# A change to a kernel

A Trainium2 kernel in raw Bass. Each change is traced through the code before it is run; then its result is given, and at the end why.

## The inputs

The reference program's inputs, by name, type and shape:

~~~text
x: float32 [8, 256, 1024]
ctx_4096: float32 [8, 256, 1024]
L0_attn_q_weight: float32 [1024, 1024]
L0_attn_q_scale: float32 [1024]
L0_attn_k_weight: float32 [256, 1024]
L0_attn_k_scale: float32 [256]
L0_attn_v_weight: float32 [256, 1024]
L0_attn_v_scale: float32 [256]
L0_attn_o_weight: float32 [1024, 1024]
L0_attn_o_scale: float32 [1024]
L0_xattn_Wq_d: float32 [1024, 128]
L0_xattn_W_qk: float32 [128, 1024]
L0_xattn_Wkv_d: float32 [1024, 64]
L0_xattn_Wv_u: float32 [64, 1024]
L0_ffn_U1: float32 [1024, 256]
L0_ffn_V1: float32 [256, 5504]
L0_ffn_U2: float32 [2752, 256]
L0_ffn_V2: float32 [256, 1024]
L0_ffn_b1: float32 [5504]
L0_ffn_b2: float32 [1024]
~~~

## The kernel

This version passes the check below. Parts that the changes do not touch are left out, as marked.

~~~python
from contextlib import ExitStack
import concourse.bass as bass
from concourse import mybir
F32 = mybir.dt.float32
F32R = mybir.dt.float32r
F16 = mybir.dt.float16
ALU = mybir.AluOpType
ACT = mybir.ActivationFunctionType
AX = mybir.AxisListType
BATCH, SEQ, D = 8, 256, 1024
P = 128
TOK = BATCH * SEQ
KB = D // P
GT = 512
NG = TOK // GT
TILES = GT // P
GB = GT // SEQ
QT = SEQ // P
HEADS, KV_HEADS = 32, 8
HD = D // HEADS
REP = HEADS // KV_HEADS
KVD = KV_HEADS * HD
KT = KVD // P
UH = GB * REP
HP = REP // 2
SUB = 3 * HD
XH, XD = 16, 64
XPAIRS = XH // 2
LQ = 128
XUH = GB * 2
INTER, RANK = 2752, 256
RB = RANK // P
FB = (INTER + P - 1) // P
FLAST = INTER - (FB - 1) * P
CB = 4
CHUNKS = (FB + CB - 1) // CB
LN_EPS = 1e-5
SIGN_EPS = 1e-8
PASSES = ((0, 0), (0, 1), (1, 0))
AHEAD = 3
LEAD = 2 * UH
Q_STACKS = 4
GROUP_HEADS = KV_HEADS * UH
SELF_UNITS = NG * KV_HEADS
SELF_HEADS = SELF_UNITS * UH
ON_SCALAR = (1, 3, 5, 7)
PT_RING, FOLD_RING = 8, 4
QB, VB, OB = KB, KB + KT, KB + 2 * KT
NSC = OB + KB
def attention_order(first, heads, side, lead):
    order = []
    for n in range(AHEAD):
        order.append(("score", first + n))
    order.append(("exp", first))
    for piece in lead:
        order += piece
    rest, finish = [], []
    for n in range(heads + 1):
        if n + AHEAD < heads:
            order.append(("score", first + n + AHEAD))
        if n < heads:
            order.append(("flip", first + n))
            if n + 1 < heads:
                order.append(("exp", first + n + 1))
            order.append(("evac", first + n))
        order += rest
        rest = []
        for piece in side.get(n, []):
            order.append(piece[0])
            rest += piece[1:]
        if finish:
            order += finish.pop(0)
        if n >= 1:
            m = n - 1
            if m % 2 == 1:
                order.append(("values", (first + m) // 2))
            if m % XUH == XUH - 1:
                unit = (first + m) // XUH
                order.append(("xend", unit))
                finish += [[("xcopy", unit)], [("xfin", unit), ("xfin_out", unit)]]
    late = rest
    for f in finish:
        late = late + f
    return order, late
def self_order():
    order = [("scales",), ("scales_out",)]
    turn = lambda ph, g, m, h: [("turn", ph, g, m, h), ("split", ph, g, m, h)]
    flip_sign = lambda i: [("sturn", i), ("sevac", i)]
    signs = lambda i: [("abs", i), ("sign", i)]
    first = [QB, QB + 1, 0, VB, VB + 1, 1, 2]
    order += [("wload", QB), ("load", "x", 0, 0), ("wload", QB + 1), ("load", "x", 0, 1), ("wload", 0)]
    loads = [("load", "x", 0, 2), ("wload", VB), ("load", "x", 0, 3), ("wload", VB + 1), ("wload", 1), ("wload", 2),
             ("wload", 3), ("wload", 4)]
    items = []
    for j in range(TILES):
        items.append((signs(first[j]), flip_sign(first[j])))
        norms = [0, 1] if j == 0 else [j + 1] if j + 1 < TILES else []
        items.append(([("norm", "x", 0, m) for m in norms], turn("x", 0, j, 0) + turn("x", 0, j, 1)))
    for i in first[TILES:]:
        items.append((signs(i), flip_sign(i)))
    load_at = {0: 1, 1: 1, 4: 1, 5: 1, 6: 1, 8: 1, 9: 1, 10: 1}
    for k in range(len(items) + 1):
        if k < len(items):
            order += items[k][0]
        if k:
            order += items[k - 1][1]
        for _ in range(load_at.get(k, 0)):
            order.append(loads.pop(0))
    order += [("ones",)] + signs(3) + loads + [("wload", 5)]
    q_parts = lambda g, tq: [[("q", g, tq, c)] + ([("q_out", g, tq)] if c == KB - 1 else []) for c in range(KB)]
    key = lambda g, kt: [("k", g, kt), ("k_out", g, kt)]
    value = lambda g, i: [("v", g, i), ("v_out", g, i)]
    o_parts = lambda g, i: [[("o", g, i, 0)], [("o", g, i, 1), ("o_out", g, i)]]
    top = lambda U: [("top", U), ("top_out", U)]
    score = lambda g, i: ("pre", g * GROUP_HEADS + i)
    order += key(0, 0)
    for part in q_parts(0, 0):
        order += part
    order += [("row_v", 0), ("row_v_out", 0)] + value(0, 0) + value(0, 1)
    for c, part in enumerate(q_parts(0, 1)):
        order += part + [score(0, c)]
    order += flip_sign(3) + key(0, 1) + top(0) + signs(4) + [("wload", OB)]
    for c, part in enumerate(q_parts(0, 2)):
        order += part + [score(0, UH + c)]
    for part in q_parts(0, 3):
        order += part
    order += flip_sign(4)
    for g in range(NG):
        side = {}
        def put(i, *piece, side=side):
            side.setdefault(i, []).extend(piece)
        if g:
            for i in range(2 * TILES - 4, 2 * TILES):
                for part in o_parts(g - 1, i):
                    put(2 * (i - 4), *part)
        for tq in range(4, KB):
            for c, part in enumerate(q_parts(g, tq)):
                put((tq - 4) * UH + 2 + c, *part)
        if g == 0:
            for tq, at in ((5, 1), (6, 9), (7, 17)):
                put(at, *signs(tq))
                put(at + 4, *flip_sign(tq))
                if tq < 7:
                    put(at + 1, ("wload", tq + 1))
            for i, at in enumerate((3, 13, 21, 41, 44, 48, 52, 56)):
                put(at, ("abs", OB + i))
                put(at + 1, ("sign", OB + i))
                put(at + 3, *flip_sign(OB + i))
            for i, at in ((1, 6), (2, 14), (3, 36), (4, 38), (5, 42), (6, 46), (7, 49)):
                put(at, ("wload", OB + i))
        if g + 1 < NG:
            for m, at in enumerate((7, 15, 23, 31) if g else (15, 20, 24, 31)):
                put(at, ("load", "x", g + 1, m))
                put(at + 5, ("norm", "x", g + 1, m))
            for m in range(TILES):
                for h in range(2):
                    put(34 + 2 * m + h, *turn("x", g + 1, m, h))
            chunks = [part for tq in range(3) for part in q_parts(g + 1, tq)]
            for c, part in enumerate(chunks):
                put(43 + c * 21 // len(chunks), *part)
        put(55, ("o_load", g, 0))
        put(57, ("o_load", g, 1))
        late = []
        for i in range(GROUP_HEADS + 8):
            step = []
            if i < GROUP_HEADS:
                step.append(("tile", g * GROUP_HEADS + i))
            if i + LEAD < GROUP_HEADS:
                step.append(score(g, i + LEAD))
            if i % UH == 1 and i // UH + 1 < KV_HEADS:
                step += top(g * KV_HEADS + i // UH + 1)
            step += side.get(i, [])
            s = (g * GROUP_HEADS + i - 5) // 4
            if i >= 5 and (i - 5) % 4 == 0 and i - 5 < GROUP_HEADS + 4:
                if i >= 9:
                    step += [("sums", s - 1)] + ([("finish", (s - 1) // GB)] if (s - 1) % GB else [])
                if i - 5 < GROUP_HEADS:
                    step += [("mix", s)] + ([("mix_out", s // GB)] if s % GB else [])
            if i < GROUP_HEADS:
                order += step
            elif step:
                late.append(step)
        if g == 0:
            order += [("row_o", 0), ("row_o_out", 0), ("row_o", 1), ("row_o_out", 1)]
        if g + 1 < NG:
            n = g + 1
            order += key(n, 0) + late[0] + key(n, 1) + late[1] + value(n, 0) + value(n, 1)
            stream = [part for i in range(4) for part in o_parts(g, i)]
            for c in range(UH):
                order += [score(n, 2 * c), score(n, 2 * c + 1)] + stream[c]
                if c == 3:
                    order += top(n * KV_HEADS) + [("o_load", g, 2)]
            order.append(("o_load", g, 3))
            for part in q_parts(n, 3):
                order += part
        else:
            for step in late:
                order += step
            for i in range(2 * TILES):
                for part in o_parts(g, i):
                    order += part
                if i in (1, 3):
                    order.append(("o_load", g, i // 2 + 2))
                if i < 3:
                    order.append(("load", "y", 0, i))
                elif i < 6:
                    order.append(("norm", "y", 0, i - 3))
    return order
def cross_order():
    tile = lambda g, t: ("y", g, t) if t < TILES else ("c", g, t - TILES)
    load = lambda g, t: ("load", *tile(g, t))
    turn = lambda g, t, h: [("turn", *tile(g, t), h), ("split", *tile(g, t), h)]
    whole = lambda *piece: [piece, (piece[0] + "_out", *piece[1:])]
    order = []
    for i, t in enumerate((0, 1, 2, 4, 5, 3, 6, 7)):
        order += turn(0, t, 0) + turn(0, t, 1)
        if i < 5:
            order.append(load(0, i + 3))
        if i == 2:
            order += [("raw_load",), ("norm", "y", 0, 3)]
        if i >= 4:
            order.append(("raw_split", i - 4))
        if i == 6:
            order += whole("lowq", 0)
    order += [("xg_load", 0, j) for j in range(XPAIRS)]
    late = []
    for g in range(NG):
        if g:
            order += whole("lowq", g)
        order += late + whole("xq", g, 0) + whole("xq", g, 1) + whole("lowkv", g)
        if g == 0:
            order += [load(1, t) for t in range(3)]
        for i in range(5):
            order += whole("vup", g, i)
        side = {}
        for j in range(XPAIRS):
            if g + 1 < NG:
                side[j * XUH] = [turn(g + 1, j, 0)]
                if j + 1 < TILES:
                    side[j * XUH].append([("norm", "y", g + 1, j + 1)])
                side[j * XUH + 3] = [turn(g + 1, j, 1)]
                if j + 3 < 2 * TILES:
                    side[j * XUH + 3].append([load(g + 1, j + 3)])
            if j + 2 < XPAIRS:
                side[j * XUH + 1] = [whole("xq", g, j + 2)]
        lead = [whole("vup", g, i) for i in range(5, 2 * TILES)]
        if g + 1 < NG:
            lead.insert(0, [("norm", "y", g + 1, 0)])
        if g + 2 < NG:
            for j in range(3):
                side[(5 + j) * XUH + 3].append([load(g + 2, j)])
        if g + 1 == NG:
            for j in range(TILES):
                side.setdefault((3 + j) * XUH, []).append([("load", "z", 0, j)])
            for j in range(TILES):
                side.setdefault((4 + j) * XUH, []).append([("norm", "z", 0, j)])
        body, late = attention_order(g * XPAIRS * XUH, XPAIRS * XUH, side, lead)
        order += body
    return order + late
def ffn_order():
    turn = lambda g, i: [("turn", "z", g, i // 2, i % 2), ("split", "z", g, i // 2, i % 2)]
    order = [("u1_load", 0), ("u2_zero",)]
    for i in range(2 * TILES):
        order += turn(0, i)
        if i == 1:
            order += [("u1_load", 1), ("iw_load", 0)]
        if i == 2:
            order.append(("b1_load",))
        if i == 3:
            order.append(("iw_load", 1))
        if i in (1, 3):
            order.append(("u1_split", (i - 1) // 2))
    order += [("b1",), ("b1_out",)]
    down = lambda g, i: [("down", g, i // 2, i % 2)] + ([("down_out", g, i // 2)] if i % 2 else [])
    for i in range(2 * RB):
        order += down(0, i)
    order += [("b2_load",), ("iw", 0, 0), ("iw", 0, 1)]
    for g in range(NG):
        plan = {f: [] for f in range(FB)}
        if g:
            for i in range(2 * TILES):
                plan[i + 1].append([("y", g - 1, i), ("y_out", g - 1, i)])
                if i in (1, 3):
                    plan[i + 2].append([("y_load", g - 1, i // 2 + 2)])
        if g + 1 < NG:
            for i, f in enumerate((5, 6, 7, 11)):
                plan[f].append([("load", "z", g + 1, i)])
                plan[f + 1].append([("norm", "z", g + 1, i)])
            for i in range(2 * TILES):
                plan[i + 9].append(turn(g + 1, i))
            for i in range(2 * RB):
                plan[i + 17].append(down(g + 1, i))
        if g == 0:
            for c in range(2, CHUNKS):
                plan[CB * (c - 2)].insert(0, [("iw_load", c)])
            for i in range(RB):
                plan[3 + CB * i].append([("v2_load", i)])
        plan[FB - 2].append([("y_load", g, 0)])
        plan[FB - 1].append([("y_load", g, 1)])
        if g == NG - 1:
            plan[FB - 1] += [[("y_load", g, 2)], [("y_load", g, 3)]]
        for f in range(FB):
            order.append(("dw", g, f))
            if f + 2 < FB:
                order.append(("iw", g, f + 2))
            elif g + 1 < NG:
                order.append(("iw", g + 1, f + 2 - FB))
            order.append(("gu", g, f))
            order += [piece[0] for piece in plan[f]]
            if f:
                order.append(("z", g, f - 1))
            for piece in plan[f]:
                order += piece[1:]
        order += [("z", g, FB - 1), ("z_out", g)]
    for i in range(2 * TILES):
        order += [("y", NG - 1, i), ("y_out", NG - 1, i)]
    return order
ORDER = self_order() + [("phase", 2)] + cross_order() + [("phase", 3)] + ffn_order()
BANKED = {"scales": "scales_out", "sturn": "sevac", "turn": "split", "row_v": "row_v_out", "row_o": "row_o_out",
# ... lines 320 to 322 left out
CHUNKED = ("q", "o", "down")
def bank_uses():
    free, count, out = [(0, None), (1, None)], [0, 0], {}
    back = {v: k for k, v in BANKED.items()}
    for step in ORDER:
        if step[0] in BANKED and not (step[0] in CHUNKED and step[-1]):
            b, giver = free.pop(0)
            key = step[1:-1] if step[0] in CHUNKED else step[1:]
            out[(BANKED[step[0]], *key)] = (b, count[b], giver)
            count[b] += 1
        elif step[0] in back:
            free.append((out[step][0], step))
    return out
def ordinals(*kinds):
    return {step: i for i, step in enumerate(s for s in ORDER if s[0] in kinds)}
def row_buffers():
    out, before, last, count = {}, {}, {}, {"xin": 0, "xres": 0}
    for step in ORDER:
# ... lines 341 to 345 left out
        elif step[0] in ("o_load", "v2_load") or step == ("u1_load", 0):
# ... lines 347 to 355 left out
        before[step] = last.get((ring, b))
        last[ring, b] = step
    return out, before
BANK_USE = bank_uses()
ROWS, ROWS_BEFORE = row_buffers()
SPLIT = ordinals("split")
NORM = ordinals("norm")
SIGN = ordinals("sign")
EVAC_SIGN = ordinals("sevac")
STACK = ordinals("k_out", "q_out")
XSTACK = ordinals("xq_out")
STORES = {}
# ... lines 368 to 372 left out
class Port:
    def __init__(self, eng):
        self.eng, self.met = eng, {}
    def wait_ge(self, sem, value):
        if self.met.get(id(sem), 0) < value:
            self.eng.wait_ge(sem, value)
            self.met[id(sem)] = value
def as_f32(a):
    return a.bitcast(F32) if a.dtype == F32R else a
def build_program(nc, x, ctx_in, wq, qs, wk, ks, wv, vs, wo, os_, wq_d, w_qk, wkv_d, wv_u,
                  u1, v1, u2, v2, b1, b2, out):
    ctx = ExitStack()
    def sb(name, shape, dt, where=ctx):
        return where.enter_context(nc.sbuf_tensor(name, shape, dt))
    def semaphore(name):
        return ctx.enter_context(nc.semaphore(name))
    x1 = nc.dram_tensor("x1_scratch", [TOK, D], F32, kind="Internal").ap()
    x2 = nc.dram_tensor("x2_scratch", [TOK, D], F32, kind="Internal").ap()
# ... lines 391 to 421 left out
    OT = [sb("attnT_hi", [P, KB, GT], F16, mem), sb("attnT_lo", [P, KB, GT], F16, mem)]
    neg_top = [sb(f"neg_top{i}", [P, REP, GB, QT], F32, mem) for i in range(2)]
    top_rows = [sb(f"top_rows{i}", [REP * GB * QT, 2, P], F32R, mem) for i in range(2)]
    fold = [sb(f"fold{i}", [P, GT], F32, mem) for i in range(FOLD_RING)]
    sum_cols = sb("sum_cols", [P, GT], F32, mem)
# ... lines 427 to 431 left out
    PT = wide[0:PT_RING]
    prob, probT = wide[0:3], wide[3:9]
    mem = ExitStack()
    actT = {ph: [sb(f"actT_hi{i}", [P, KB, GT], F32R, mem), sb(f"actT_lo{i}", [P, KB, GT], F32R, mem)]
            for i, ph in enumerate("yc")}
    wqd = [sb(f"wq_down_{n}", [P, KB, LQ], F32R, mem) for n in ("hi", "lo")]
    wqk = [sb(f"w_qk_{n}", [P, XH * XD], F32R, mem) for n in ("hi", "lo")]
# ... lines 439 to 468 left out
    bank = [ctx.enter_context(nc.psum_tensor(f"bank{i}", [P, GT], F32)) for i in range(8)]
# ... lines 470 to 480 left out
    sem = {n: semaphore(n) for n in names}
    proj_full = [semaphore(f"proj{i}_full") for i in range(2)]
    evacuated = [semaphore(f"turned{i}_evacuated") for i in range(2)]
    landed = {"xin": [semaphore(f"xin{i}_landed") for i in range(3)],
              "xres": [semaphore(f"x_res{i}_landed") for i in range(2)]}
    stored = [semaphore(f"x_res{i}_stored") for i in range(2)]
    top_stacked = [semaphore(f"top_rows{i}_stacked") for i in range(2)]
    stacked = [semaphore(f"hi_lo{i}_stacked") for i in range(2)]
    xstacked = [semaphore(f"xhi_lo{i}_stacked") for i in range(2)]
    xg_landed = [semaphore(f"x_group{j}_landed") for j in range(XPAIRS)]
    x2_stored = [semaphore(f"x2_stored{j}") for j in range(XPAIRS)]
    iw_landed = [semaphore(f"inner_weights{c}_landed") for c in range(CHUNKS)]
    last_stored = [semaphore(f"last_out_stored{m}") for m in range(TILES)]
    def bank_of(*out_step):
        b, use, _ = BANK_USE[out_step]
        return proj[b], proj_full[b], use
# ... lines 497 to 503 left out
        if kind in ("row_v_out", "row_o_out"):
            return sem["row_copied"], 1 if kind == "row_v_out" else at[0] + 2
        if kind in ("k_out", "q_out"):
# ... lines 507 to 528 left out
    def bank_free(e, *out_step):
        giver = BANK_USE[out_step][2]
        if giver:
            e.wait_ge(*copied_out(*giver))
    def row_of(*load_step):
        ring, b, use = ROWS[load_step]
        return row_tile[ring][b], landed[ring][b], 16 * (use + 1)
    def released(load):
        if load[0] == "wload":
            return sem["sign"], SIGN["sign", load[1]] + 1
        if load[0] == "load":
            _, full, use = bank_of("split", *load[1:], 1)
            return full, use + 1
        if load[0] == "u1_load":
            return sem["u1_lo"], load[1] + 1
        if load[0] == "v2_load":
            return sem["v2_lo"], load[1] + 1
        return stored[ROWS[load][1]], 16 * STORES[load]
    def x1_ready(e, g):
        for m in range(TILES):
            e.wait_ge(*released(("o_load", g, m)))
    def turned_into(ph):
        return hT if ph == "x" else hT3 if ph == "z" else actT[ph]
    def group_turned(e, ph, g):
        e.wait_ge(sem["split_lo"], max(SPLIT["split", ph, g, m, 1] for m in range(TILES)) + 1)
    def turned_free(e, ph, g):
        if g:
            last_use = {"x": ("q_out", g - 1, KV_HEADS - 1), "y": ("lowq_out", g - 1), "c": ("lowkv_out", g - 1),
                        "z": ("down_out", g - 1, RB - 1)}[ph]
            _, full, use = bank_of(*last_use)
            e.wait_ge(full, use + 1)
    def x_sums_of(n):
        b, r = divmod(n % XUH, 2)
        return [row_sums[n // XUH % 3][:, b * QT + a, r:r + 1] for a in range(QT)]
    def head_of(n):
        U, i = divmod(n, UH)
        return (*divmod(U, KV_HEADS), *divmod(i, REP))
    def weight_rows(idx):
        if idx < VB:
            tile = rows(wq, idx) if idx < QB else rows(wk, idx - QB)
            return tile.rearrange("(i d) n -> d i n", d=HD)
        if idx < OB:
            return rows(wv, idx - VB)
        return rows(wo, idx - OB)
    def sign_home(idx):
        return sWo[:, :, (idx - OB) * P:(idx - OB + 1) * P] if idx >= OB else sW[:, :, idx * P:(idx + 1) * P]
    def inner_gu(f, n):
        return v1_all[:, :, :, f * P:f * P + n].rearrange("p r s n -> p s r n")
    ROW_FIRST = {"v": (VB, KT), "o": (OB, KB)}
    row_numbers = {("v", 0): 0, ("o", 0): 1, ("o", 1): 2}
    diag_first = {("v", 0): 0, ("o", 0): KT, ("o", 1): KT + 4}
    def tensor_program(e):
        pe = e.eng
        for kind, *at in ORDER:
# ... lines 583 to 660 left out
            elif kind == "pre":
                n = at[0]
                g, tq, b, r = head_of(n)
                U = n // UH
# ... lines 665 to 674 left out
            elif kind == "top":
                U = at[0]
                J, full, use = bank_of("top_out", U)
                e.wait_ge(sem["pre_maxed"], (U + 1) * UH)
                bank_free(e, "top_out", U)
                pe.transpose(J[0:REP * GB * QT, 0:P], neg_top[U % 2][:, :, :, :].rearrange("p r b a -> p (r b a)"),
                             ident[:, :]).then_inc(full, 1)
            elif kind == "tile":
# ... lines 683 to 693 left out
            elif kind == "mix":
                s = at[0]
                U, b = divmod(s, GB)
                g, tq = divmod(U, KV_HEADS)
                e.wait_ge(sem["v_set"], 2 * (g + 1))
# ... lines 699 to 707 left out
                t.then_inc(sem["mixed"], 1)
            elif kind == "sums":
                s = at[0]
                U, b = divmod(s, GB)
                e.wait_ge(sem["consts"], 4)
                e.wait_ge(sem["folded"], 2 * s + 2)
# ... lines 714 to 720 left out
            elif kind == "score":
                n = at[0]
                U = n // XUH
                g, j = divmod(U, XPAIRS)
                b, r = divmod(n % XUH, 2)
                S = scores[n % 3]
# ... lines 727 to 748 left out
            elif kind == "values":
                s = at[0]
                U, b = divmod(s, GB)
                g, j = divmod(U, XPAIRS)
                e.wait_ge(sem["xv_dve"], 4 * (g + 1))
# ... lines 754 to 792 left out
            elif kind == "xq":
# ... lines 794 to 797 left out
                bank_free(e, "xq_out", g, j)
                for n, (wp, ap) in enumerate(PASSES):
                    t = pe.matmul(J[:, :], wqk[wp][:, j * P:(j + 1) * P], cq[:, ap, :], start=n == 0, stop=n == 2)
                t.then_inc(full, 1)
# ... lines 802 to 812 left out
            elif kind == "xfin":
                U = at[0]
# ... lines 815 to 838 left out
            elif kind == "gu":
                g, f = at
                W = g * FB + f
                e.wait_ge(sem["iw_lo"], W + 1)
                e.wait_ge(sem["p_lo"], RB * (g + 1))
                for s in range(2):
                    G = bank[(2 * W + s) % 4]
# ... lines 846 to 852 left out
            elif kind == "z":
                g, f = at
                W = g * FB + f
# ... lines 856 to 877 left out
    def scalar_program(e):
        act = e.eng
        for kind, *at in ORDER:
# ... lines 881 to 914 left out
            elif kind == "top_out":
                U = at[0]
                J, full, use = bank_of("top_out", U)
                e.wait_ge(full, use + 1)
                if U > 1:
                    e.wait_ge(top_stacked[U % 2], 32 * (U // 2))
                act.activation(top_rows[U % 2][:, 0, :], J[0:REP * GB * QT, 0:P], ACT.Copy).then_inc(sem["top_hi"], 1)
            elif kind == "tile":
                m = at[0]
# ... lines 924 to 928 left out
            elif kind == "mix_out":
                U = at[0]
                e.wait_ge(sem["mixed"], GB * (U + 1))
                if U:
                    e.wait_ge(sem["attn_out"], U)
                act.activation(OTs_self[:, :], mixed[:, :], ACT.Copy).then_inc(sem["mix_copied"], 1)
            elif kind == "exp":
                n = at[0]
                U = n // XUH
# ... lines 938 to 941 left out
                if n > 2:
                    e.wait_ge(sem["flipped"], n - 2)
                for a, total in enumerate(x_sums_of(n)):
                    t = act.activation(Pb[:, a * SEQ:(a + 1) * SEQ], S[:, a * SEQ:(a + 1) * SEQ], ACT.Exp,
                                       bias=mx[:, a:a + 1], accum_out=total)
# ... lines 947 to 976 left out
            elif kind == "vup_out" and at[1] % 2:
# ... lines 978 to 980 left out
                if g:
                    e.wait_ge(sem["valued"], g * XPAIRS * GB)
                t = act.activation(xv[:, i // 2, GT:2 * GT], J[:, :], ACT.Copy)
                t.then_inc(sem["xv_act"], 1)
            elif kind == "xcopy":
                U = at[0]
                e.wait_ge(sem["valued"], (U + 1) * GB)
                if U > 1:
                    _, full, use = bank_of("xfin_out", U - 2)
# ... lines 990 to 1003 left out
            elif kind == "iw":
                g, f = at
                W = g * FB + f
# ... lines 1007 to 1013 left out
            elif kind == "dw":
                g, f = at
                W = g * FB + f
# ... lines 1017 to 1023 left out
            elif kind == "gu":
                g, f = at
                W = g * FB + f
# ... lines 1027 to 1044 left out
    def iw_total(c):
        return 16 * (3 if (c + 1) * CB * P <= INTER else 4)
    def phase_done(e, phase):
        if phase == 2:
            e.wait_ge(sem["attn_lo"], SELF_UNITS)
            e.wait_ge(sem["attn_out"], SELF_UNITS)
            e.wait_ge(sem["o_dve"], 2 * 2 * TILES * NG)
            e.wait_ge(sem["mixed"], SELF_UNITS * GB)
            e.wait_ge(sem["summed"], SELF_UNITS * GB)
        else:
            e.wait_ge(sem["xadded"], NG * XPAIRS)
            e.wait_ge(sem["xnormed"], NG * XPAIRS)
            for j in range(XPAIRS):
                e.wait_ge(x2_stored[j], 16 * NG)
    def vector_program(e):
        dve = e.eng
        for kind, *at in ORDER:
# ... lines 1062 to 1064 left out
                                sc_rows[:, :].rearrange("p (i d) -> p d i", d=HD)).then_inc(sem["scale_mixed"], 1)
            elif kind == "scales_out":
                J, full, use = bank_of("scales_out")
                e.wait_ge(full, use + 1)
                dve.tensor_copy(sc[:, 0:VB], J[:, NSC:NSC + VB])
                dve.tensor_copy(sc[:, VB:NSC], J[:, VB:NSC]).then_inc(sem["scale_cols"], 1)
            elif kind == "abs":
                idx = at[0]
                k = SIGN["sign", idx]
                c = slice(idx, idx + 1)
                e.wait_ge(sem["abs"], k + 1)
                dve.tensor_scalar(s_mean[:, c], abs_sum[:, c], 1.0 / D, SIGN_EPS, ALU.mult, ALU.max).then_inc(
                    sem["mean_dve"], 1)
                e.wait_ge(sem["mean_dve"], k + 1)
                e.wait_ge(sem["scale_cols"], 1)
                dve.scalar_tensor_tensor(chan[:, c], s_mean[:, c], HD ** -0.5 if idx < QB else 1.0, sc[:, c],
                                         ALU.mult, ALU.mult).then_inc(sem["chan"], 1)
            elif kind == "sevac":
                J, full, use = bank_of("sevac", *at)
                e.wait_ge(full, use + 1)
                t = dve.tensor_copy(sign_home(at[0]), J[:, :].bitcast(F16).rearrange("p (k n) -> p k n", k=KB))
                t.then_inc(sem["sign_set"], 1)
            elif kind == "norm":
                k = NORM[(kind, *at)]
                buf, land, count = row_of("load", *at)
                st = bn[k % 2]
                e.wait_ge(land, count)
                if k > 1:
                    e.wait_ge(sem["ln_done"], k - 1)
                for i in range(2):
                    t = dve.bn_stats(st[:, 6 * i:6 * i + 6], buf[:, GT * i:GT * (i + 1)])
                t.then_inc(sem["ln_stat"], 1)
                e.wait_ge(sem["ln_stat"], 3 * k + 1)
                dve.bn_aggr(st[:, 12:14], st[:, 0:12]).then_inc(sem["ln_stat"], 1)
                e.wait_ge(sem["ln_stat"], 3 * k + 2)
                dve.tensor_scalar(st[:, 12:13], st[:, 12:13], -1.0, None, ALU.mult)
                dve.tensor_scalar(st[:, 14:15], st[:, 13:14], LN_EPS, None, ALU.add).then_inc(sem["ln_stat"], 1)
            elif kind == "split":
                ph, g, m, half = at
                J, full, use = bank_of("split", *at)
                hi, lo = (a[:, 4 * half:4 * half + 4, m * P:(m + 1) * P] for a in turned_into(ph))
                e.wait_ge(sem["split_hi"], SPLIT[(kind, *at)] + 1)
                t = dve.tensor_tensor(lo, J[:, :].rearrange("p (k n) -> p k n", k=4), as_f32(hi), ALU.subtract)
                t.then_inc(sem["split_lo"], 1)
            elif kind in ("row_v", "row_o"):
                which = kind[-1]
                first, n = ROW_FIRST[which]
                for i in range(min(4, n)):
                    idx = first + 4 * at[0] + i
                    d = diag_first[which, at[0]] + i
                    e.wait_ge(sem["chan"], SIGN["sign", idx] + 1)
                    e.wait_ge(sem["consts"], 3)
                    if which == "o" and i < 2:
                        _, full, use = bank_of("row_o_out" if at[0] else "row_v_out", 0)
                        e.wait_ge(full, use + 1)
                    elif which == "o":
                        e.wait_ge(sem["row_set"], 1 + 3 * at[0] + i - 1)
                    dve.tensor_scalar(tmp[d % 2][:, 0:P], ident[:, :], chan[:, idx:idx + 1], None,
                                      ALU.mult).then_inc(sem["diag"], 1)
            elif kind in ("row_v_out", "row_o_out"):
                which = kind[4]
                J, full, use = bank_of(kind, *at)
                n = min(4, ROW_FIRST[which][1])
                e.wait_ge(full, use + 1)
                if which == "v":
                    v_row = row_scale["v"]
                    dve.tensor_copy(v_row[:, :], J[:, 0:n * P]).then_inc(sem["row_copied"], 1)
                    e.wait_ge(sem["row_copied"], 1)
                    dve.tensor_reduce(v_most[:, 0:1], v_row[:, :], AX.X, ALU.max,
                                      apply_absolute_value=True).then_inc(sem["v_norm"], 1)
                    e.wait_ge(sem["v_norm"], 1)
                    dve.tensor_scalar(v_most[:, 0:1], v_most[:, 0:1], 1e-30, None, ALU.max).then_inc(sem["v_norm"], 1)
                    e.wait_ge(sem["v_norm"], 2)
                    dve.reciprocal(v_most[:, 1:2], v_most[:, 0:1]).then_inc(sem["v_norm"], 1)
                    e.wait_ge(sem["v_norm"], 3)
                    dve.tensor_scalar(v_row[:, :], v_row[:, :], v_most[:, 1:2], None, ALU.mult).then_inc(
                        sem["v_norm"], 1)
                else:
                    e.wait_ge(sem["v_norm"], 2)
                    dve.tensor_scalar(row_scale["o"][:, at[0] * GT:at[0] * GT + n * P], J[:, 0:n * P],
                                      v_most[:, 0:1], None, ALU.mult).then_inc(sem["row_copied"], 1)
            elif kind in ("k_out", "q_out"):
                J, full, use = bank_of(kind, *at)
                s = STACK[(kind, *at)]
                idx = at[1] + (QB if kind == "k_out" else 0)
                b = hl[s % 2]
                e.wait_ge(sem["stack_hi"], s + 1)
                t = dve.scalar_tensor_tensor(b[:, 1, :], J[:, :], chan[:, idx:idx + 1], b[:, 0, :].bitcast(F32),
                                             ALU.mult, ALU.subtract)
                t.then_inc(sem["stack_lo"], 1)
            elif kind == "v_out":
                g, pair = at
                J, full, use = bank_of("v_out", g, pair)
                cvb = row_scale["v"][:, :].rearrange("p (o n) -> p o n", o=1).to_broadcast([P, 2, KVD])
                e.wait_ge(full, use + 1)
                e.wait_ge(sem["v_norm"], 4)
                if g:
                    e.wait_ge(sem["mixed"], g * KV_HEADS * GB)
                t = dve.tensor_tensor(vall[:, 2 * pair:2 * pair + 2, :], J[:, :].rearrange("p (o n) -> p o n", o=2),
                                      cvb, ALU.mult)
                t.then_inc(sem["v_set"], 1)
            elif kind == "ones":
                dve.memset(kst[SUB:SUB + 2, :, :].bitcast(F32), 1.0).then_inc(sem["ones_set"], 1)
            elif kind == "pre":
                n = at[0]
                g, tq, b, r = head_of(n)
                U = n // UH
                if n % UH == 0 and U > 1:
                    _, full, use = bank_of("top_out", U - 2)
                    e.wait_ge(full, use + 1)
                e.wait_ge(sem["pre_scored"], n + 1)
                dve.tensor_reduce(neg_top[U % 2][:, r, b, :], tops[n % 2][:, :].rearrange("p (a b) -> p a b", a=QT),
                                  AX.X, ALU.max, negate=True).then_inc(sem["pre_maxed"], 1)
            elif kind == "top_out":
                U = at[0]
                J, full, use = bank_of("top_out", U)
                a = top_rows[U % 2]
                e.wait_ge(sem["top_hi"], U + 1)
                dve.tensor_tensor(a[:, 1, :], J[0:REP * GB * QT, 0:P], a[:, 0, :].bitcast(F32),
                                  ALU.subtract).then_inc(sem["top_lo"], 1)
            elif kind == "finish":
                U = at[0]
                e.wait_ge(sem["summed"], GB * (U + 1))
                e.wait_ge(sem["recip"], U)
                dve.transpose(sum_cols[:, :], summed[:, :]).then_inc(sem["sum_turned"], 1)
                e.wait_ge(sem["sum_turned"], U + 1)
                e.wait_ge(sem["recip_set"], U)
                dve.reciprocal(recip[:, :], sum_cols[:, :].rearrange("p (a b) -> p a b", b=32)[:, :, 0]).then_inc(
                    sem["recip"], 1)
                e.wait_ge(sem["recip"], U + 1)
                e.wait_ge(sem["attn_out"], U)
                dve.transpose(R_sb[:, :].rearrange("p (a b) -> p a b", b=32),
                              recip[:, :].rearrange("p (a o) -> p a o", o=1).to_broadcast([P, GT // 32, 32])).then_inc(
                    sem["recip_set"], 1)
                e.wait_ge(sem["recip_set"], U + 1)
                e.wait_ge(sem["mix_copied"], U + 1)
                e.wait_ge(sem["attn_lo"], U)
                dve.tensor_tensor(OTn[:, :], OTs_self[:, :], R_sb[:, :], ALU.mult).then_inc(sem["attn_out"], 1)
            elif kind == "score":
                n = at[0]
                e.wait_ge(sem["scored"], n + 1)
                dve.tensor_reduce(neg_max[n % 4][:, 0:QT], scores[n % 3][:, :].rearrange("p (a b) -> p a b", a=QT),
                                  AX.X, ALU.max, negate=True).then_inc(sem["maxed"], 1)
            elif kind == "evac":
                n = at[0]
                if n % 8 not in ON_SCALAR:
                    e.wait_ge(sem["flipped"], n + 1)
                    if n > 5:
                        e.wait_ge(sem["valued"], (n - 6) // 2 + 1)
                    dve.tensor_copy(probT[n % 6][:, :], turned[n % 2][:, :]).then_inc(evacuated[n % 2], 1)
            elif kind == "o_out":
                g, i = at
                m, n = divmod(i, 2)
                j = g * 2 * TILES + i
                J, full, use = bank_of("o_out", g, i)
                buf, land, count = row_of("o_load", g, m)
                xs = buf[:, n * GT:(n + 1) * GT]
                y = tmp[j % 2]
                e.wait_ge(sem["row_copied"], 3)
                e.wait_ge(full, use + 1)
                if j > 1:
                    e.wait_ge(sem["o_dve"], 2 * (j - 1))
                t = dve.tensor_tensor(y[:, :], J[:, :], row_scale["o"][:, n * GT:(n + 1) * GT], ALU.mult)
                t.then_inc(sem["o_dve"], 1)
                e.wait_ge(sem["o_dve"], 2 * j + 1)
                e.wait_ge(land, count)
                dve.tensor_tensor(xs, xs, y[:, :], ALU.add).then_inc(sem["o_dve"], 1)
            elif kind == "phase":
                phase_done(e, at[0])
            elif kind == "raw_split":
                i = at[0]
                if i == 0:
                    e.wait_ge(sem["raw_hi"], 1)
                    dve.tensor_tensor(wqd[1][:, :, :], raw_qd, wqd[0][:, :, :].bitcast(F32),
                                      ALU.subtract).then_inc(sem["raw_lo"], 1)
                elif i == 1:
                    for c in range(2):
                        e.wait_ge(sem["raw_hi"], 2 + c)
                        dve.tensor_tensor(wkv[1][:, :, c, :], raw_kvd, wkv[0][:, :, c, :].bitcast(F32),
                                          ALU.subtract).then_inc(sem["raw_lo"], 1)
                elif i == 2:
                    e.wait_ge(sem["raw_hi"], 4)
                    dve.tensor_tensor(wqk[1][:, :], xg[:, 2, :], wqk[0][:, :].bitcast(F32),
                                      ALU.subtract).then_inc(sem["raw_lo"], 1)
                else:
                    e.wait_ge(sem["raw_hi"], 5)
                    dve.tensor_tensor(wvu[XD:P, :], xg[XD:P, 3, :], wvu[XD:P, :].bitcast(F32),
                                      ALU.subtract).then_inc(sem["raw_lo"], 1)
            elif kind in ("lowq_out", "lowkv_out"):
                g = at[0]
                J, full, use = bank_of(kind, g)
                a, hi, lo = (cq, "cq_hi", "cq_lo") if kind == "lowq_out" else (ckv[g % 2], "ckv_hi", "ckv_lo")
                e.wait_ge(sem[hi], g + 1)
                t = dve.tensor_tensor(a[:, 1, :], J[:, :], a[:, 0, :].bitcast(F32), ALU.subtract)
                t.then_inc(sem[lo], 1)
            elif kind == "xq_out":
                J, full, use = bank_of("xq_out", *at)
                s = XSTACK[("xq_out", *at)]
                b = xhl[s % 2]
                e.wait_ge(sem["xstack_hi"], s + 1)
                t = dve.scalar_tensor_tensor(b[:, 1, :], J[:, :], XD ** -0.5, b[:, 0, :].bitcast(F32),
                                             ALU.mult, ALU.subtract)
                t.then_inc(sem["xstack_lo"], 1)
            elif kind == "vup_out" and at[1] % 2 == 0:
                g, i = at
                J, full, use = bank_of("vup_out", g, i)
                e.wait_ge(full, use + 1)
                if g:
                    e.wait_ge(sem["valued"], g * XPAIRS * GB)
                t = dve.tensor_copy(xv[:, i // 2, 0:GT], J[:, :])
                t.then_inc(sem["xv_dve"], 1)
            elif kind == "xend":
                U = at[0]
                e.wait_ge(sem["exped"], (U + 1) * XUH)
                if U > 1:
                    e.wait_ge(sem["xnormed"], U - 1)
                dve.reciprocal(xr[U % 2][:, :, :], row_sums[U % 3][:, :, 0:2]).then_inc(sem["xrecip"], 1)
            elif kind == "xfin_out":
                U = at[0]
                J, full, use = bank_of("xfin_out", U)
                heads4 = lambda a: a.rearrange("p (a r d) -> p a r d", a=TILES, r=2)
                e.wait_ge(full, use + 1)
                e.wait_ge(sem["xrecip"], U + 1)
                if U > 1:
                    e.wait_ge(sem["xadded"], U - 1)
                t = dve.tensor_tensor(
                    heads4(tmp[U % 2][:, :]), heads4(J[:, :]),
                    xr[U % 2][:, :, :].rearrange("p a (r o) -> p a r o", o=1).to_broadcast([P, TILES, 2, XD]),
                    ALU.mult)
                t.then_inc(sem["xnormed"], 1)
            elif kind == "u1_split":
                i = at[0]
                buf, land, count = row_of("u1_load", i)
                e.wait_ge(sem["u1_hi"], i + 1)
                dve.tensor_tensor(u1s[1][:, 4 * i:4 * i + 4, :], buf[:, :].rearrange("p (k n) -> p k n", k=4),
                                  u1s[0][:, 4 * i:4 * i + 4, :].bitcast(F32), ALU.subtract).then_inc(sem["u1_lo"], 1)
            elif kind == "b1_out":
                J, full, use = bank_of("b1_out")
                e.wait_ge(full, use + 1)
                dve.tensor_copy(b1c[:, :], J[:, 0:2 * FB]).then_inc(sem["b1_set"], 1)
            elif kind == "v2_load":
                i = at[0]
                buf, land, count = row_of("v2_load", i)
                e.wait_ge(sem["v2_hi"], i + 1)
                dve.tensor_tensor(v2s[1][:, i, :], buf[:, :], v2s[0][:, i, :].bitcast(F32),
                                  ALU.subtract).then_inc(sem["v2_lo"], 1)
            elif kind == "down_out":
                g, r = at
                J, full, use = bank_of("down_out", g, r)
                e.wait_ge(sem["p_hi"], RB * g + r + 1)
                t = dve.tensor_tensor(pT[g % 2][1][:, r, :], J[:, :], pT[g % 2][0][:, r, :].bitcast(F32),
                                      ALU.subtract)
                t.then_inc(sem["p_lo"], 1)
            elif kind == "dw":
                g, f = at
                W = g * FB + f
# ... lines 1321 to 1323 left out
            elif kind == "gu":
                g, f = at
                W = g * FB + f
# ... lines 1327 to 1354 left out
    def gpsimd_program(e):
# ... lines 1356 to 1364 left out
        for kind, *at in ORDER:
# ... lines 1366 to 1382 left out
            elif kind == "finish":
                U = at[0]
# ... lines 1385 to 1413 left out
            elif kind == "xfin_out":
                U = at[0]
# ... lines 1416 to 1431 left out
            elif kind == "iw":
                g, f = at
                W = g * FB + f
# ... lines 1435 to 1444 left out
    def sync_program(e):
        sp = e.eng
        reload = []
        for kind, *at in ORDER:
# ... lines 1449 to 1480 left out
            elif kind == "k_out":
# ... lines 1482 to 1484 left out
                if g:
                    e.wait_ge(sem["tiled"], g * GROUP_HEADS)
                for part, homes in ((0, (0, 1)), (1, (2,))):
                    e.wait_ge(sem["stack_hi"] if part == 0 else sem["stack_lo"], s + 1)
# ... lines 1489 to 1491 left out
            elif kind == "q_out":
                g, tq = at
                U = g * KV_HEADS + tq
# ... lines 1495 to 1503 left out
            elif kind == "top_out":
                U = at[0]
# ... lines 1506 to 1541 left out
            elif kind == "xfin_out":
                U = at[0]
# ... lines 1544 to 1592 left out
        def _(eng):
            sync_program(Port(eng))
        @block.tensor
        def _(eng):
            tensor_program(Port(eng))
        @block.scalar
        def _(eng):
            scalar_program(Port(eng))
        @block.vector
        def _(eng):
            vector_program(Port(eng))
        @block.gpsimd
        def _(eng):
            gpsimd_program(Port(eng))
    ctx.close()
_INS = ["x", "ctx_4096", "L0_attn_q_weight", "L0_attn_q_scale", "L0_attn_k_weight", "L0_attn_k_scale",
# ... lines 1609 to 1611 left out
def kernel(**inputs):
# ... lines 1613 to 1617 left out
    for name in _INS:
# ... lines 1619 to 1622 left out
        args.append(nc.dram_tensor(f"in_{name}", a.shape, mybir.dt.from_np(a.dtype), kind="ExternalInput").ap())
    args.append(nc.dram_tensor("out", (TOK, D), F32, kind="ExternalOutput").ap())
# ... lines 1625 to 1628 left out
~~~

## The check

Each version is built for the chip and then run in the instruction-level simulator with its race detector on. The run must end, and the outputs must be finite and agree with the reference within bounds. A version can fail by a data race, a semaphore race, a deadlock, NaN or inf, wrong values, a read of memory that it has not written, or a refusal by the build. The simulator fills memory that was never written with NaN and refuses most reads of bytes that still belong to an earlier tile.

## Change 1, to the kernel above

~~~diff
--- before.py
+++ after.py
@@ -161,7 +161,8 @@
         put(55, ("o_load", g, 0))
         put(57, ("o_load", g, 1))
         late = []
-        for i in range(GROUP_HEADS + 8):
+        ends = {}
+        for i in range(GROUP_HEADS + 12):
             step = []
             if i < GROUP_HEADS:
                 step.append(("tile", g * GROUP_HEADS + i))
@@ -173,9 +174,14 @@
             s = (g * GROUP_HEADS + i - 5) // 4
             if i >= 5 and (i - 5) % 4 == 0 and i - 5 < GROUP_HEADS + 4:
                 if i >= 9:
-                    step += [("sums", s - 1)] + ([("finish", (s - 1) // GB)] if (s - 1) % GB else [])
+                    step.append(("sums", s - 1))
+                    if (s - 1) % GB:
+                        for k, piece in enumerate(("sum_turn", "recip_turn", "finish")):
+                            ends[i + 1 + k] = (piece, (s - 1) // GB)
                 if i - 5 < GROUP_HEADS:
                     step += [("mix", s)] + ([("mix_out", s // GB)] if s % GB else [])
+            if i in ends:
+                step.append(ends[i])
             if i < GROUP_HEADS:
                 order += step
             elif step:
@@ -184,7 +190,7 @@
             order += [("row_o", 0), ("row_o_out", 0), ("row_o", 1), ("row_o_out", 1)]
         if g + 1 < NG:
             n = g + 1
-            order += key(n, 0) + late[0] + key(n, 1) + late[1] + value(n, 0) + value(n, 1)
+            order += key(n, 0) + late[0] + key(n, 1) + late[1] + late[2] + value(n, 0) + late[3] + value(n, 1) + late[4]
             stream = [part for i in range(4) for part in o_parts(g, i)]
             for c in range(UH):
                 order += [score(n, 2 * c), score(n, 2 * c + 1)] + stream[c]
@@ -1182,7 +1188,7 @@
                 e.wait_ge(sem["top_hi"], U + 1)
                 dve.tensor_tensor(a[:, 1, :], J[0:REP * GB * QT, 0:P], a[:, 0, :].bitcast(F32),
                                   ALU.subtract).then_inc(sem["top_lo"], 1)
-            elif kind == "finish":
+            elif kind == "sum_turn":
                 U = at[0]
                 e.wait_ge(sem["summed"], GB * (U + 1))
                 e.wait_ge(sem["recip"], U)
@@ -1191,11 +1197,15 @@
                 e.wait_ge(sem["recip_set"], U)
                 dve.reciprocal(recip[:, :], sum_cols[:, :].rearrange("p (a b) -> p a b", b=32)[:, :, 0]).then_inc(
                     sem["recip"], 1)
+            elif kind == "recip_turn":
+                U = at[0]
                 e.wait_ge(sem["recip"], U + 1)
                 e.wait_ge(sem["attn_out"], U)
                 dve.transpose(R_sb[:, :].rearrange("p (a b) -> p a b", b=32),
                               recip[:, :].rearrange("p (a o) -> p a o", o=1).to_broadcast([P, GT // 32, 32])).then_inc(
                     sem["recip_set"], 1)
+            elif kind == "finish":
+                U = at[0]
                 e.wait_ge(sem["recip_set"], U + 1)
                 e.wait_ge(sem["mix_copied"], U + 1)
                 e.wait_ge(sem["attn_lo"], U)
~~~

### Trace

**Step 1: the hunks.**
- Hunk 1 adds the dict `ends` and changes the loop bound in `self_order` from `GROUP_HEADS + 8` to `GROUP_HEADS + 12`. This affects how many `late` steps can form.
- Hunk 2 replaces the single order item `finish` by three items: `sum_turn`, `recip_turn` and `finish`. They go one, two and three loop trips after the `sums` that used to carry `finish`, appended at the end of the step.
- Hunk 3 changes the splice for `g + 1 < NG` from `late[0]`, `late[1]` to `late[0]` through `late[4]`, around `key` and `value`.
- Hunk 4 renames the head of the vector branch to `sum_turn`: transpose of `summed` into `sum_cols`, then reciprocal into `recip`, with semaphores `summed`, `recip`, `sum_turned`, `recip_set`.
- Hunk 5 adds the branches `recip_turn` (transpose into `R_sb`, waits `recip` and `attn_out`) and `finish` (multiply into `OTn`, increments `attn_out`).

**Step 2: constants and the places of the pieces.** GT=512 and SEQ=256, so GB=2. REP=4, so UH=8. KV_HEADS=8, so GROUP_HEADS=64, NG=4 and SELF_UNITS=32. The guarded block runs for i = 5, 9, ..., 69, since `i - 5 < 68`.
- First trip, g=0, i=9: s=1, `sums 0`, and 0 % 2 is 0, so nothing is put in `ends`.
- i=13: s=2, `sums 1`, which is odd, so `ends[14]` = sum_turn 0, `ends[15]` = recip_turn 0, `ends[16]` = finish 0.
- Middle, i=37: s-1=7, U=3, at 38, 39 and 40.
- i=61: s=14, s-1=13, U=6, at 62, 63 and **64**.
- i=69: s=16, s-1=15, U=7, at 70, 71 and 72. The new bound 76 reaches 72, so all three are generated.

No two entries share a key, because the entries start every 8 trips and span three.

**Step 3: what does `late` hold?** A step goes to `late` if `i >= GROUP_HEADS` and it is not empty. Could `side` add to i >= 64? The largest keys are `43 + 23 * 21 // 24` = 63, `56 + 3` = 59 and 57, so it does not. `top` needs `i // UH + 1 < 8`, which is false from i=56 on. `score` needs `i + 16 < 64`. So for g=0:
- i=64: `[finish 6]` becomes late[0].
- i=65: s=15, giving `sums 14`, `mix 15`, `mix_out 7`, becomes late[1].
- i=69: `sums 15` becomes late[2] (no mix, since 64 < 64 is false).
- i=70: `sum_turn 7` becomes late[3].
- i=71: `recip_turn 7` becomes late[4].
- i=72: `finish 7` becomes late[5].

That is six entries. In the old code only i=65 and i=69 were non-empty, which agrees with the old splice of exactly two.

**Step 4: is every entry placed in the order?** The new line reads `key(n, 0) + late[0] + key(n, 1) + late[1] + late[2] + value(n, 0) + late[3] + value(n, 1) + late[4]`. late[5] appears nowhere. `late` is reset by `late = []` at the next g, and `o_parts`, `score` and `top` do not use it. So `("finish", 7)` is lost for g=0, and likewise `("finish", 15)` and `("finish", 23)`. Only g=3 takes the `for step in late` branch and keeps `("finish", 31)`. The splice was apparently counted with five entries, missing that finish 6 falls at i=64.

**Step 5: does Python stop on the missing item?** `bank_uses` looks at `BANKED` kinds and their outputs. The `BANKED` lines are partly left out, but `finish` takes no printed bank through `bank_of`. No dictionary lookup of a `finish` key is seen in the printed lines. `row_buffers` and `copied_out` are partly left out and cannot be read fully. Nothing printed refuses the order.

**Step 6: who waits for the lost increment?** The vector `finish` ends with `ALU.mult).then_inc(sem["attn_out"], 1)`, the only printed increment of `attn_out`. Its intended count is one per unit: `phase_done` waits `attn_out` for `SELF_UNITS` = 32, and `mix_out` waits for U. Counts on vector after group 0: finish 0 to 6 give 7. Then group 1, U=8:
- `sum_turn 8` waits `summed` >= 18, `recip` >= 8 (met by sum_turn 7) and `recip_set` >= 8 (met by recip_turn 7). This runs only if `summed` arrives.
- `recip_turn 8` does `e.wait_ge(sem["attn_out"], U)`, that is 8. The count is 7. The next vector item that would increment it, `finish 8`, is behind this wait on the same in-order queue.
- On the scalar side, `mix_out 8` waits `attn_out` >= 8 before its copy, so `mix_copied` never reaches 9. Even a vector queue that got past would stop in `finish 8` on `mix_copied` >= 9.

The vector queue never advances past `recip_turn 8`, and the scalar queue never past `mix_out 8`. `Port.met` only suppresses waits already met, and value 8 was not waited for successfully before. The wait cannot be met on any schedule.

**Step 7: can something stop sooner?** The output projection of group 0 reads `OT`, filled from `OTn` by GpSimd work in the partly left-out `finish` branch, which is also skipped for U=7. If the tensor's `o` waits for `attn_lo` >= 8, it stops there first. If its wait is weaker, stale data might be read, but those lines are not printed. `phase_done` waits `attn_lo` for SELF_UNITS, so one increment per unit is implied, and a proper group wait also ends in a stall. Both paths give the same kind of failure.

**Step 8: the split itself, before the loss.** Does another vector instruction slipped between the pieces break a hazard?
- `sum_cols`: sum_turn U+1 writes it after `recip` >= U+1, which says that the reciprocal has read it.
- `recip`: the write waits `recip_set` >= U, after the previous transpose read it.
- `R_sb`: recip_turn waits `attn_out` >= U, after the multiply read it.
- `OTn`: finish waits `attn_lo` >= U.
- `U = at[0]` is rebound in both new branches.

All waits travelled with their instructions, so no ordering is lost. `summed` in PSUM is read a trip later, while the next `sums` comes at i+4; its tensor waits are left out, but the semaphore `sum_turned` is still raised by that same read.

For the early units, does the later placement form a cycle? mix_out 1 at i=17 waits `attn_out` >= 1, from finish 0 at i=16, which needs `mix_copied` >= 1 from i=9. No cycle there.

**Step 9: weighing.** The split keeps its hazards covered. The certain fault is the dropped late[5]: three `finish` items vanish, `attn_out` sticks at 7, and vector and scalar wait for 8 for ever, if the output projection has not already stalled on unit 7. The only competitor is a stale read in unprinted tensor lines, which would need a missing wait. The forecast is a deadlock early in the second group or at the first group's output projection.

Verdict before the run: it deadlocks (chance of passing: 2 in 100).

### Result

The version deadlocked.

~~~text
DeadlockException: Deadlock detected!
simulate(): machine quiescent with 7 timeline(s) still parked — deadlock:
  Core 0: ACT waits for PE, PE waits for PL, PL waits for ACT.
  Core 0: ACT is stuck at I-10826 (EventSemaphore, just before kernel.py:927): proj1_full (Sem188) is 33 and must be >= 35. PE I-2402 (Matmult, kernel.py:782) would add 1, but comes 20 instructions after I-2380, where PE is stuck; 171 more instructions would add to it.
  Core 0: PE is stuck at I-2380 (EventSemaphore, just before kernel.py:782): attn_lo (Sem137) is 7 and must be >= 8. PL I-17174 (TensorTensor, kernel.py:1403) would add 1, but comes 16 instructions after I-17147, where PL is stuck; 21 more instructions would add to it.
  Core 0: PL is stuck at I-17147 (EventSemaphore, just before kernel.py:1381): tile_exped (Sem127) is 64 and must be >= 66. ACT I-10833 (Activation, kernel.py:934) would add 1, but comes 5 instructions after I-10826, where ACT is stuck; 191 more instructions would add to it.
  Core 0: DVE is stuck at I-13908 (TensorReduce, kernel.py:1182): pre_scored (Sem122) is 66 and must be >= 67. PE I-2391 (Matmult, kernel.py:677) would add 1, but comes 10 instructions after I-2380, where PE is stuck; 189 more instructions would add to it.
  Core 0: SP is stuck at I-226 (DMACopy, kernel.py:1527): o_dve (Sem138) is 0 and must be >= 4. DVE I-13913 (TensorTensor, kernel.py:1237) would add 1, but comes 3 instructions after I-13908, where DVE is stuck; 63 more instructions would add to it.
~~~

## Trying a fix

Steps 4 and 7 found this: the splice drops `late[5]`, so `finish` of unit 7 is never ordered. PE parks at `attn_lo` 7 of 8; ACT, PL, DVE and SP wait behind it. The repair must order `late[5]` before `stream[0]` for every spliced group.

~~~diff
--- before.py
+++ after.py
@@ -191,5 +191,5 @@
         if g + 1 < NG:
             n = g + 1
-            order += key(n, 0) + late[0] + key(n, 1) + late[1] + late[2] + value(n, 0) + late[3] + value(n, 1) + late[4]
+            order += key(n, 0) + late[0] + key(n, 1) + late[1] + late[2] + value(n, 0) + late[3] + value(n, 1) + late[4] + late[5]
             stream = [part for i in range(4) for part in o_parts(g, i)]
             for c in range(UH):
~~~

All six late steps now enter the order, so units 7, 15 and 23 get their `finish`, and `attn_out` and `attn_lo` can reach 32. `finish` 7 follows `mix_out` 7 and `recip_turn` 7 and precedes the output projection. The run already passed the other late pieces of group 0. The remaining risk is a left-out wait in a later group that the first stop hid; it looks small. Chance of passing: 92 in 100.

The patched version passed the check.

The pass confirms that placing `late[5]` suffices under the check; the patched version was not run on a chip. It cures the fault and keeps the three-way split and its waits. For units 7, 15 and 23, however, `recip_turn` and `finish` now follow each other with no item between them. The forecast's worry about a left-out wait in a later group did not show. The fixed indices remain, while the branch for g=3 already loops over `late`.

## Why change 1 failed

Every engine program walks the same `ORDER`, so an item missing there takes away its work on every engine with a branch for it, and a wait that counts on that work is left with the increments of later units, which here come after the instructions where the engines are stuck. Before the change `finish` stood in the same step as its `sums`, and the splice named both late steps.

The Trainium skill's page "Debugging Trainium Hangs" lists unsatisfiable semaphore waits as a cause of hangs, so a chip would hang too; not run.

The trace in hindsight. The forecast was right: it named both a stall early in the second group and one at the first group's output projection, and the run stopped at the second of these. Steps 3 and 4 decided it and hold. Step 6's stalls at `recip_turn` 8 and `mix_out` 8 are later consequences that the run did not reach; step 7's conditional alternative is what happened. That rested on left-out Tensor and GpSimd lines, and the message settles it, together with step 7's doubt about a stale read. Step 8's finding that the split kept its waits fits the patched version, which retains the split and passes.

To carry over. When a schedule change splits one step over later loop trips and the leftovers are placed by fixed indices, enumerate the leftover list by hand, including pieces of the previous unit that now cross the loop's end, and check that each entry is placed once.
